# Gated cross-attention and sign-weight MLP block in raw Bass: hand-written semaphores, four 512-row chunks, next chunk's attention interleaved with the current MLP

A Trainium2 kernel in raw Bass, reviewed for correctness before it was run.

## The reference

~~~python
import numpy as np
import jax
import jax.numpy as jnp
def _softmax(x, axis=-1):
    return jax.nn.softmax(x, axis=axis)
def _gelu(x):
    return jax.nn.gelu(x, approximate=True)
def _silu(x):
    return jax.nn.silu(x)
def _sigmoid(x):
    return jax.nn.sigmoid(x)
def _layernorm(x, axis=-1, eps=1e-05):
    m = jnp.mean(x, axis=axis, keepdims=True)
    v = jnp.var(x, axis=axis, keepdims=True)
    return (x - m) / jnp.sqrt(v + eps)
def _scatter_add(tgt, idx, src, axis=0):
    return tgt.at[idx].add(src)
def _segment_sum(src, seg, n):
    return jax.ops.segment_sum(src, seg, n)
kernel_name = 'mk_flamingo_gated_d1_seqx_r4_97c036'
def setup_inputs(seed: int=0):
    np.random.seed(seed)
    _w = jnp.asarray
    def _rec_inputs():
        import jax
        import jax.numpy as jnp
        _rk = jax.random.key(seed)
        x = 7.22e-05 + 1 * jax.random.normal(jax.random.fold_in(_rk, 1), (2, 1024, 256), jnp.float32)
        _lenS = 1024 - jax.random.randint(jax.random.fold_in(_rk, 7), (2,), 0, max(1, 1024 // 4) + 1, jnp.int32)
        _lenS2 = 77 - jax.random.randint(jax.random.fold_in(_rk, 8), (2,), 0, max(1, 77 // 4) + 1, jnp.int32)
        _ctx_1024P = jax.random.normal(jax.random.fold_in(_rk, 11), (2, 16, 256), jnp.float32)
        _ctx_1024c = jax.random.dirichlet(jax.random.fold_in(_rk, 511), 0.3 * jnp.ones((16,), jnp.float32), (2, 77))
        _ctx_1024t = jnp.einsum('bsk,bkd->bsd', _ctx_1024c, _ctx_1024P)
        _ctx_1024t = _ctx_1024t * jax.lax.rsqrt(jnp.mean(jnp.square(_ctx_1024t)) + 1e-12) * 0.953939
        ctx_1024 = 4.13588e-05 + 0.999923 * (_ctx_1024t + 0.3 * jax.random.normal(jax.random.fold_in(_rk, 611), (2, 77, 256), jnp.float32))
        _validS = jnp.arange(1024)[None, :] < _lenS[:, None]
        _validS2 = jnp.arange(77)[None, :] < _lenS2[:, None]
        _causal = jnp.tril(jnp.ones((1024, 1024), dtype=bool))
        mask_BxS2_bk0 = jnp.logical_not(jnp.broadcast_to(_validS2[:, :], (2, 77)))
        _g = jax.random.normal(jax.random.fold_in(_rk, 9001), (2, 1), jnp.float32)
        _g = jnp.sign(_g) * jnp.maximum(jnp.abs(_g), 1.0) + (_g == 0) * 1.0
        g_xattn = _g[0]
        g_ffn = _g[1]
        return (x, ctx_1024, mask_BxS2_bk0, g_xattn, g_ffn)
    x, ctx_1024, mask_BxS2_bk0, g_xattn, g_ffn = _rec_inputs()
    def _L0_xattn_setup():
        import jax, jax.numpy as jnp
        import numpy as np
        B, LQ, LK = (4, 512, 512)
        DQ = DK = DV = DH = 256
        def _xavier(key, shape):
            fan_out, fan_in = shape
            bound = float(np.sqrt(6.0 / (fan_in + fan_out)))
            return jax.random.uniform(key, shape, jnp.float32, -bound, bound)
        key = jax.random.key(seed)
        ks = jax.random.split(key, 6)
        query = jax.random.normal(ks[0], (B, LQ, DQ), jnp.float32)
        k_in = jax.random.normal(ks[1], (B, LK, DK), jnp.float32)
        key_mask = jax.random.randint(ks[2], (B, LK), 0, 2).astype(bool)
        Wk = _xavier(ks[3], (2 * DH, DK))
        bk = jnp.zeros((2 * DH,), jnp.float32)
        Wq = _xavier(ks[4], (DH, DQ))
        bq = jnp.zeros((DH,), jnp.float32)
        Wfc = _xavier(ks[5], (DV, DH))
        bfc = jnp.zeros((DV,), jnp.float32)
        return {'query': query, 'key': k_in, 'key_mask': key_mask, 'Wq': Wq, 'bq': bq, 'Wk': Wk, 'bk': bk, 'Wfc': Wfc, 'bfc': bfc}
    _L0_xattn_all = _L0_xattn_setup()
    _L0_xattn_in = {k: v for k, v in _L0_xattn_all.items() if k in ('Wq', 'bq', 'Wk', 'bk', 'Wfc', 'bfc')}
    del _L0_xattn_all
    def _L0_ffn_setup():
        import jax, jax.numpy as jnp
        import numpy as np
        import math
        D_IN = 256
        FEATURES = (1024, 1024, 256)
        BATCH, SEQ = (8, 512)
        def _conn_dense(kernel_bool, x):
            w = jnp.where(kernel_bool, jnp.float32(1.0), jnp.float32(-1.0))
            return x @ w
        key = jax.random.key(seed)
        kx, kk0, kk1, kk2 = jax.random.split(key, 4)
        x = jax.random.normal(kx, (BATCH, SEQ, D_IN), dtype=jnp.float32)
        k0 = jax.random.randint(kk0, (2 * D_IN, FEATURES[0]), 0, 2).astype(jnp.bool_)
        k1 = jax.random.randint(kk1, (FEATURES[0], FEATURES[1]), 0, 2).astype(jnp.bool_)
        k2 = jax.random.randint(kk2, (FEATURES[1], FEATURES[2]), 0, 2).astype(jnp.bool_)
        s0 = jnp.asarray(1.0 / math.sqrt(2 * D_IN), dtype=jnp.float32)
        s1 = jnp.asarray(1.0 / math.sqrt(FEATURES[0]), dtype=jnp.float32)
        s2 = jnp.asarray(1.0 / math.sqrt(FEATURES[1]), dtype=jnp.float32)
        return {'x': x, 'k0': k0, 'k1': k1, 'k2': k2, 's0': s0, 's1': s1, 's2': s2}
    _L0_ffn_all = _L0_ffn_setup()
    _L0_ffn_in = {k: v for k, v in _L0_ffn_all.items() if k in ('k0', 'k1', 'k2', 's0', 's1', 's2')}
    del _L0_ffn_all
    return {'x': x, 'ctx_1024': ctx_1024, 'mask_BxS2_bk0': mask_BxS2_bk0, 'g_xattn': g_xattn, 'g_ffn': g_ffn, 'L0_xattn_Wq': _L0_xattn_in['Wq'], 'L0_xattn_bq': _L0_xattn_in['bq'], 'L0_xattn_Wk': _L0_xattn_in['Wk'], 'L0_xattn_bk': _L0_xattn_in['bk'], 'L0_xattn_Wfc': _L0_xattn_in['Wfc'], 'L0_xattn_bfc': _L0_xattn_in['bfc'], 'L0_ffn_k0': _L0_ffn_in['k0'], 'L0_ffn_k1': _L0_ffn_in['k1'], 'L0_ffn_k2': _L0_ffn_in['k2'], 'L0_ffn_s0': _L0_ffn_in['s0'], 'L0_ffn_s1': _L0_ffn_in['s1'], 'L0_ffn_s2': _L0_ffn_in['s2']}
def reference(x, ctx_1024, mask_BxS2_bk0, g_xattn, g_ffn, L0_xattn_Wq, L0_xattn_bq, L0_xattn_Wk, L0_xattn_bk, L0_xattn_Wfc, L0_xattn_bfc, L0_ffn_k0, L0_ffn_k1, L0_ffn_k2, L0_ffn_s0, L0_ffn_s1, L0_ffn_s2):
    import jax
    import jax.numpy as jnp
    def _L0_xattn_ref(query, key, key_mask, Wq, bq, Wk, bk, Wfc, bfc):
        import jax, jax.numpy as jnp
        import numpy as np
        B, LQ, LK = (4, 512, 512)
        DQ = DK = DV = DH = 256
        def _xavier(key, shape):
            fan_out, fan_in = shape
            bound = float(np.sqrt(6.0 / (fan_in + fan_out)))
            return jax.random.uniform(key, shape, jnp.float32, -bound, bound)
        bs, timesteps, _ = key.shape
        dim = DH
        q = query @ Wq.T + bq
        c = (key @ Wk.T + bk).reshape(bs, timesteps, 2, dim)
        k = c[:, :, 0]
        v = c[:, :, 1]
        scores = jnp.einsum('bqd,bkd->bqk', q, k)
        scores = jnp.where(key_mask[:, None, :], -jnp.inf, scores)
        attn = jax.nn.softmax(scores, axis=-1)
        out = jnp.einsum('bqk,bkd->bqd', attn, v)
        out = out @ Wfc.T + bfc
        return out
    def _L0_ffn_ref(x, k0, k1, k2, s0, s1, s2):
        import jax, jax.numpy as jnp
        import numpy as np
        import math
        D_IN = 256
        FEATURES = (1024, 1024, 256)
        BATCH, SEQ = (8, 512)
        def _conn_dense(kernel_bool, x):
            w = jnp.where(kernel_bool, jnp.float32(1.0), jnp.float32(-1.0))
            return x @ w
        h = jnp.concatenate([x, -x], axis=-1)
        h = s0 * _conn_dense(k0, h)
        h = jax.nn.relu(h) * 2
        h = s1 * _conn_dense(k1, h)
        h = jax.nn.relu(h) * 2
        h = s2 * _conn_dense(k2, h)
        return h
    x = x + jnp.tanh(g_xattn[0]) * _L0_xattn_ref(_layernorm(x, axis=-1), ctx_1024, mask_BxS2_bk0, L0_xattn_Wq, L0_xattn_bq, L0_xattn_Wk, L0_xattn_bk, L0_xattn_Wfc, L0_xattn_bfc)
    x = x + jnp.tanh(g_ffn[0]) * _L0_ffn_ref(_layernorm(x, axis=-1), L0_ffn_k0, L0_ffn_k1, L0_ffn_k2, L0_ffn_s0, L0_ffn_s1, L0_ffn_s2)
    return x
_drawn_inputs = setup_inputs
def setup_inputs(seed=0):
    import zlib
    import numpy as np
    out = dict(_drawn_inputs(seed))
    spreads = {'L0_xattn_bq': (0.0, 0.1), 'L0_xattn_bk': (0.0, 0.1), 'L0_xattn_bfc': (0.0, 0.1)}
    factors = {}
    for name, (base, spread) in spreads.items():
        noise = np.random.default_rng([zlib.crc32(name.encode()), seed]).standard_normal(out[name].shape)
        drawn = base * np.exp(spread * noise) if base else spread * noise
        out[name] = jnp.asarray(drawn.astype(out[name].dtype))
    for name, factor in factors.items():
        out[name] = (out[name] * factor).astype(out[name].dtype)
    return out
~~~

## The kernel

A first version; none has passed the check yet.

The kernel computes a gated cross-attention layer and a gated three-layer sign-weight MLP over 2048 rows, in four chunks of 512. The query projection is folded into the keys and the output projection into the values during setup, so each chunk needs only scores, softmax and one value matmul. The MLP runs in fp16, with each activation split into a high and a low half to keep near-fp32 accuracy. While the second MLP layer of one chunk runs, the attention and normalisation of the next chunk are slotted between its matmuls, with every engine synchronised by explicit semaphores.

~~~python
from contextlib import ExitStack
import numpy as np
import concourse.bass as bass
from concourse import mybir
P = 128
B, S, D, L, H = 2, 1024, 256, 77, 1024
CHUNK = 512
NC = B * S // CHUNK
CB = S // CHUNK
T = CHUNK // P
KD = D // P
KH = H // P
BL = B * L
HB = 2 * KH
NF = 4
N_SCALE = 2.0 ** 10
W0_SCALE = 2.0 ** -4
W1_SCALE = 2.0 ** -10
OUT_SCALE = 4.0 / (N_SCALE * W0_SCALE * W1_SCALE)
MASKED = -1e30
EPS = 1e-5
RSQRT_GUESS = float(0x5F3759DF)
LN_STEPS = 3 + 3 * 3
ATTEND_STEPS = 2 * LN_STEPS + 8
def flamingo_kernel(nc, x, xT, ctxT, wkT, wq, wfcT, bias_cols, bfc, mask, scalars, k0, k1, k2, out):
    f32, f16, u8, i32 = mybir.dt.float32, mybir.dt.float16, mybir.dt.uint8, mybir.dt.int32
    ALU, ACT, AX = mybir.AluOpType, mybir.ActivationFunctionType, mybir.AxisListType
    x_rows = x.rearrange("(c p t) d -> p c t d", c=NC, p=P)
    out_rows = out.rearrange("(c p t) d -> p c t d", c=NC, p=P)
    ctx = ExitStack()
    with ctx:
        def sb(name, shape, dt=f32):
            return ctx.enter_context(nc.sbuf_tensor(name, shape, dt))
        def sem(name):
            return ctx.enter_context(nc.semaphore(name))
        x_sb = sb("x_sb", [P, NC, T, D])
        xT_sb = sb("xT_sb", [P, KD, CHUNK])
        ctxT_sb = sb("ctxT_sb", [P, KD, BL])
        wkT_sb = sb("wkT_sb", [P, KD, 2 * D])
        wq_sb = sb("wq_sb", [P, KD, D])
        wfcT_sb = sb("wfcT_sb", [P, KD, D])
        cols = sb("cols", [P, 6])
        bfc_sb = sb("bfc_sb", [L, D])
        mask_sb = sb("mask_sb", [P, BL], u8)
        scal = sb("scal", [P, 5])
        k0_sb = sb("k0_sb", [P, 2 * KD, H], u8)
        k1_sb = sb("k1_sb", [P, KH, H], u8)
        k2_sb = sb("k2_sb", [P, KH, D], u8)
        W0 = sb("W0", [P, KD, H], f16)
        W0_bottom = sb("W0_bottom", [P, KD, H], f16)
        W1 = sb("W1", [P, KH, H], f16)
        W2 = sb("W2", [P, KH, D], f16)
        ident = sb("ident", [P, P])
        ones = sb("ones", [P, P])
        wq_mean = sb("wq_mean", [P, 2, KD])
        wqc = sb("wqc", [P, KD, D])
        bq_wide = sb("bq_wide", [P, KD, P])
        KT = sb("KT", [P, KD, BL])
        VT = sb("VT", [P, KD, BL])
        G = sb("G", [P, KD, NC, L])
        key_bias = sb("key_bias", [P, NC, L])
        V2 = sb("V2", [L, NC, D])
        gates = sb("gates", [P, 2])
        gate_x = sb("gate_x", [P, NC])
        all_masked = sb("all_masked", [P, 4, B])
        signs = sb("signs", [P, 3, 2])
        weight_scale = sb("weight_scale", [P, 5])
        out_gate = sb("out_gate", [P, 3])
        stats = sb("stats", [P, T, 6])
        mean_var = sb("mean_var", [P, T, 2])
        rs_var = sb("rs_var", [P, T])
        rs_half = sb("rs_half", [P, T], i32)
        rs_y = sb("rs_y", [P, 4, T])
        rs_t = sb("rs_t", [P, 2, T])
        rstd_q = sb("rstd_q", [P, T])
        scores = sb("scores", [P, T, L])
        neg_max = sb("neg_max", [P, T])
        probs = sb("probs", [P, T, L])
        prob_sum = sb("prob_sum", [P, T])
        row_scale = sb("row_scale", [P, 2, T])
        probsT = sb("probsT", [L, CHUNK])
        xn = sb("xn", [P, T, D])
        nT = [sb(f"nT_{h}", [P, KD, CHUNK], f16) for h in ("hi", "lo")]
        h1 = [sb(f"h1_{h}", [P, KH, CHUNK], f16) for h in ("hi", "lo")]
        h2 = [sb(f"h2_{h}", [P, KH, CHUNK], f16) for h in ("hi", "lo")]
        hid = [ctx.enter_context(nc.psum_tensor(f"hid{i}", [P, 512], f32)) for i in range(NF)]
        aux = [ctx.enter_context(nc.psum_tensor(f"aux{i}", [P, 512], f32)) for i in range(4)]
        ps_K, ps_V, ps_G, ps_qb = (h[:, 0:BL * n].rearrange("p (a b) -> p a b", a=n)
                                   for h, n in zip(hid, (KD, KD, KD, 1)))
        ps_V2 = aux[2]
        ps_scores = aux[0][:, 0:T * L].rearrange("p (t l) -> p t l", t=T)
        ps_probsT = aux[1]
        ps_nT = aux[0:2]
        ps_rows = [aux[2 + t // 2][:, (t % 2) * D:(t % 2 + 1) * D] for t in range(T)]
        ctx_in, wk_in, wq_in, wfc_in = sem("ctx_in"), sem("wk_in"), sem("wq_in"), sem("wfc_in")
        cols_in, scal_in, mask_in, bfc_in = sem("cols_in"), sem("scal_in"), sem("mask_in"), sem("bfc_in")
        x_in = [sem(f"x_in{c}") for c in range(NC)]
        xT_in = sem("xT_in")
        k0_in, k1_in, k2_in = sem("k0_in"), [sem(f"k1_in{i}") for i in range(2)], sem("k2_in")
        ident_step = sem("ident_step")
        ones_set = sem("ones_set")
        setup_step = sem("setup_step")
        wqc_done, bq_wide_done = sem("wqc_done"), sem("bq_wide_done")
        kv_mm = sem("kv_mm")
        KT_done, VT_done, G_done, V2_done = sem("KT_done"), sem("VT_done"), sem("G_done"), sem("V2_done")
        gates_done, weight_scale_done = sem("gates_done"), sem("weight_scale_done")
        W0_bottom_done, W0_done, W1_done, W2_done = (sem("W0_bottom_done"), sem("W0_done"),
                                                     sem("W1_done"), sem("W2_done"))
        attend_step = sem("attend_step")
        scores_mm, neg_max_done, probs_done = sem("scores_mm"), sem("neg_max_done"), sem("probs_done")
        probsT_mm, probsT_done, values_mm = sem("probsT_mm"), sem("probsT_done"), sem("values_mm")
        xn_done, nT_mm, nT_hi_done, nT_lo_done = (sem("xn_done"), sem("nT_mm"), sem("nT_hi_done"),
                                                  sem("nT_lo_done"))
        hidden_mm, hi_done, lo_done = sem("hidden_mm"), sem("hi_done"), sem("lo_done")
        rows_mm, rows_done = sem("rows_mm"), sem("rows_done")
        stored = sem("stored")
        block = ctx.enter_context(nc.Block())
        @block.sync
        def _(sp):
            sp.dma_start(ctxT_sb[:], ctxT).then_inc(ctx_in, 16)
            sp.dma_start(wkT_sb[:, :, 0:D], wkT[:, :, 0:D]).then_inc(wk_in, 16)
            sp.dma_start(xT_sb[:], xT[:, 0]).then_inc(xT_in, 16)
            sp.dma_start(x_sb[:, 0], x_rows[:, 0]).then_inc(x_in[0], 16)
            sp.dma_start(wkT_sb[:, :, D:2 * D], wkT[:, :, D:2 * D]).then_inc(wk_in, 16)
            sp.dma_start(wfcT_sb[:], wfcT).then_inc(wfc_in, 16)
            for i in range(2):
                half = slice(i * KH // 2, (i + 1) * KH // 2)
                sp.dma_start(k1_sb[:, half], k1[:, half]).then_inc(k1_in[i], 16)
            sp.dma_start(k2_sb[:], k2).then_inc(k2_in, 16)
            for c in range(1, NC):
                sp.dma_start(x_sb[:, c], x_rows[:, c]).then_inc(x_in[c], 16)
            with sp.Fori(0, NC - 1) as c:
                sp.wait_ge(scores_mm, c + 1)
                sp.dma_start(xT_sb[:], xT[:, bass.ds(c + 1, 1)]).then_inc(xT_in, 16)
                sp.wait_ge(rows_done, T * c + T)
                sp.dma_start(out_rows[:, bass.ds(c, 1)], x_sb[:, bass.ds(c, 1)]).then_inc(stored, 16)
            for t in range(T):
                sp.wait_ge(rows_done, T * (NC - 1) + t + 1)
                sp.dma_start(out_rows[:, NC - 1, t], x_sb[:, NC - 1, t]).then_inc(stored, 16)
            sp.wait_ge(stored, 16 * (NC - 1 + T))
        @block.gpsimd
        def _(pool):
            nc.gpsimd.memset(ones[:], 1.0).then_inc(ones_set, 1)
            nc.gpsimd.memset(ident[:], 0.0).then_inc(ident_step, 1)
            pool.wait_ge(ident_step, 1)
            nc.gpsimd.affine_select(out=ident[:], in_=ident[:], compare_op=ALU.not_equal, fill=1.0, base=0,
                                    pattern=[[-1, P]], channel_multiplier=1).then_inc(ident_step, 1)
            pool.wait_ge(weight_scale_done, 1)
            for k in range(KH):
                if k % (KH // 2) == 0:
                    pool.wait_ge(k1_in[k // (KH // 2)], 16)
                nc.gpsimd.tensor_scalar(W1[:, k], k1_sb[:, k], weight_scale[:, 2:3], weight_scale[:, 3:4],
                                        ALU.mult, ALU.add).then_inc(W1_done, 1)
            pool.wait_ge(k2_in, 16)
            nc.gpsimd.tensor_scalar(W2[:], k2_sb[:], 2.0, -1.0, ALU.mult, ALU.add).then_inc(W2_done, 1)
        @block.scalar
        def _(act):
            act.dma_start(wq_sb[:], wq).then_inc(wq_in, 16)
            act.dma_start(cols[:], bias_cols).then_inc(cols_in, 16)
            act.dma_start(scal[:], scalars.partition_broadcast(P)).then_inc(scal_in, 16)
            act.dma_start(mask_sb[:], mask.partition_broadcast(P)).then_inc(mask_in, 16)
            act.dma_start(bfc_sb[:], bfc.partition_broadcast(L)).then_inc(bfc_in, 16)
            act.dma_start(k0_sb[:], k0).then_inc(k0_in, 16)
            act.preload_act_table(ACT.Exp)
            def exponentials(c):
                act.wait_ge(neg_max_done, c + 1)
                for t in range(T):
                    nc.scalar.activation(probs[:, t], scores[:, t], ACT.Exp, bias=neg_max[:, t:t + 1], scale=1.0,
                                         accum_out=prob_sum[:, t:t + 1]).then_inc(probs_done, 1)
            def copy_probsT(c):
                act.wait_ge(probsT_mm, c + 1)
                nc.scalar.activation(probsT[:], ps_probsT[0:L, :], ACT.Copy).then_inc(probsT_done, 1)
            def split_hi(c):
                for k in range(KD):
                    act.wait_ge(nT_mm, KD * c + k + 1)
                    nc.scalar.activation(nT[0][:, k], ps_nT[k][:, :], ACT.Copy, scale=N_SCALE).then_inc(nT_hi_done, 1)
            def mlp(c, attend_next):
                for n in range(HB):
                    h = (h1, h2)[n // KH][0]
                    act.wait_ge(hidden_mm, HB * c + n + 1)
                    nc.scalar.activation(h[:, n % KH], hid[n % NF][:, :], ACT.Relu).then_inc(hi_done, 1)
                    if attend_next and n == 10:
                        exponentials(c + 1)
                    if attend_next and n == 11:
                        copy_probsT(c + 1)
                    if attend_next and n == 14:
                        split_hi(c + 1)
            act.wait_ge(cols_in, 16)
            act.wait_ge(kv_mm, 1)
            for m in range(KD):
                nc.scalar.activation(KT[:, m], ps_K[:, m], ACT.Identity, bias=cols[:, m:m + 1]).then_inc(KT_done, 1)
            act.wait_ge(scal_in, 16)
            nc.scalar.activation(gates[:], scal[:, 0:2], ACT.Tanh).then_inc(gates_done, 1)
            act.wait_ge(kv_mm, 2)
            for b in range(B):
                for i in range(CB):
                    nc.scalar.activation(G[:, :, b * CB + i], ps_G[:, :, b * L:(b + 1) * L],
                                         ACT.Copy).then_inc(G_done, 1)
            act.wait_ge(kv_mm, 4)
            for m in range(KD):
                nc.scalar.activation(VT[:, m], ps_V[:, m], ACT.Identity,
                                     bias=cols[:, KD + m:KD + m + 1]).then_inc(VT_done, 1)
            act.wait_ge(k0_in, 16)
            act.wait_ge(weight_scale_done, 1)
            nc.scalar.activation(W0_bottom[:], k0_sb[:, KD:2 * KD], ACT.Copy,
                                 scale=weight_scale[:, 1:2]).then_inc(W0_bottom_done, 1)
            exponentials(0)
            copy_probsT(0)
            split_hi(0)
            with act.Fori(0, NC - 1) as c:
                mlp(c, True)
            mlp(NC - 1, False)
        @block.vector
        def _(dve):
            V = nc.vector
            def rsqrt_rows(base, dst):
                V.tensor_scalar(rs_var[:], mean_var[:, :, 1], EPS, None, ALU.add).then_inc(attend_step, 1)
                dve.wait_ge(attend_step, base + 1)
                V.tensor_scalar(rs_half[:], rs_var[:].bitcast(i32), 1, None,
                                ALU.logical_shift_right).then_inc(attend_step, 1)
                dve.wait_ge(attend_step, base + 2)
                V.tensor_scalar(rs_y[:, 0].bitcast(i32), rs_half[:], -1.0, RSQRT_GUESS,
                                ALU.mult, ALU.add).then_inc(attend_step, 1)
                for i in range(3):
                    y = rs_y[:, i]
                    dve.wait_ge(attend_step, base + 3 * i + 3)
                    V.tensor_tensor(rs_t[:, 0], y, y, ALU.mult).then_inc(attend_step, 1)
                    dve.wait_ge(attend_step, base + 3 * i + 4)
                    V.scalar_tensor_tensor(rs_t[:, 1], rs_t[:, 0], -0.5, rs_var[:],
                                           ALU.mult, ALU.mult).then_inc(attend_step, 1)
                    dve.wait_ge(attend_step, base + 3 * i + 5)
                    V.scalar_tensor_tensor(dst if i == 2 else rs_y[:, i + 1], rs_t[:, 1], 1.5, y,
                                           ALU.add, ALU.mult).then_inc(attend_step, 1)
            def rows_of(c, t):
                return x_sb[:, c, t] if isinstance(c, int) else x_sb[:, bass.ds(c, 1), t]
            def query_rstd(c):
                base = ATTEND_STEPS * c
                for t in range(T):
                    last = V.bn_stats(stats[:, t], rows_of(c, t))
                last.then_inc(attend_step, 1)
                dve.wait_ge(attend_step, base + 1)
                for t in range(T):
                    last = V.bn_aggr(mean_var[:, t], stats[:, t])
                last.then_inc(attend_step, 1)
                dve.wait_ge(attend_step, base + 2)
                rsqrt_rows(base + 2, rstd_q[:])
            def softmax_max(c):
                base = ATTEND_STEPS * c + 2 + LN_STEPS
                dve.wait_ge(attend_step, base)
                dve.wait_ge(scores_mm, c + 1)
                bias = key_bias[:, c] if isinstance(c, int) else key_bias[:, bass.ds(c, 1)]
                for t in range(T):
                    last = V.scalar_tensor_tensor(scores[:, t], ps_scores[:, t], rstd_q[:, t:t + 1], bias,
                                                  ALU.mult, ALU.add)
                last.then_inc(attend_step, 1)
                dve.wait_ge(attend_step, base + 1)
                V.reduce_max(neg_max[:], scores[:], AX.X, negate=True).then_inc(neg_max_done, 1)
            def residual_and_norm(c):
                base = ATTEND_STEPS * c + 3 + LN_STEPS
                dve.wait_ge(probs_done, T * c + T)
                V.reciprocal(row_scale[:, 0], prob_sum[:]).then_inc(attend_step, 1)
                dve.wait_ge(attend_step, base + 1)
                gate = gate_x[:, c:c + 1] if isinstance(c, int) else gate_x[:, bass.ds(c, 1)]
                V.tensor_scalar(row_scale[:, 1], row_scale[:, 0], gate, None, ALU.mult).then_inc(attend_step, 1)
                dve.wait_ge(attend_step, base + 2)
                for t in range(T):
                    dve.wait_ge(values_mm, T * c + t + 1)
                    last = V.scalar_tensor_tensor(rows_of(c, t), ps_rows[t], row_scale[:, 1, t:t + 1], rows_of(c, t),
                                                  ALU.mult, ALU.add)
                last.then_inc(attend_step, 1)
                dve.wait_ge(attend_step, base + 3)
                for t in range(T):
                    last = V.bn_stats(stats[:, t], rows_of(c, t))
                last.then_inc(attend_step, 1)
                dve.wait_ge(attend_step, base + 4)
                for t in range(T):
                    last = V.bn_aggr(mean_var[:, t], stats[:, t])
                last.then_inc(attend_step, 1)
                dve.wait_ge(attend_step, base + 5)
                rsqrt_rows(base + 5, row_scale[:, 0])
                dve.wait_ge(attend_step, base + 5 + LN_STEPS)
                for t in range(T):
                    V.tensor_scalar(xn[:, t], rows_of(c, t), mean_var[:, t, 0:1], row_scale[:, 0, t:t + 1],
                                    ALU.subtract, ALU.mult).then_inc(xn_done, 1)
            def split_lo(c):
                for k in range(KD):
                    dve.wait_ge(nT_hi_done, KD * c + k + 1)
                    V.scalar_tensor_tensor(nT[1][:, k], ps_nT[k][:, :], N_SCALE, nT[0][:, k],
                                           ALU.mult, ALU.subtract).then_inc(nT_lo_done, 1)
            def mlp(c, attend_next):
                for n in range(HB):
                    hi, lo = (h1, h2)[n // KH]
                    dve.wait_ge(hi_done, HB * c + n + 1)
                    V.scalar_tensor_tensor(lo[:, n % KH], hid[n % NF][:, :], 0.0, hi[:, n % KH],
                                           ALU.max, ALU.subtract).then_inc(lo_done, 1)
                    if attend_next and n == 8:
                        query_rstd(c + 1)
                    if attend_next and n == 9:
                        softmax_max(c + 1)
                    if attend_next and n == 12:
                        residual_and_norm(c + 1)
                    if attend_next and n == 14:
                        split_lo(c + 1)
                for t in range(T):
                    dve.wait_ge(rows_mm, T * c + t + 1)
                    V.scalar_tensor_tensor(rows_of(c, t), ps_rows[t], out_gate[:, 2:3], rows_of(c, t),
                                           ALU.mult, ALU.add).then_inc(rows_done, 1)
            dve.wait_ge(scal_in, 16)
            V.tensor_scalar(signs[:, 0], scal[:, 2:4], 0.0, None, ALU.is_lt).then_inc(setup_step, 1)
            dve.wait_ge(setup_step, 1)
            V.scalar_tensor_tensor(signs[:, 1], scal[:, 2:4], 0.0, signs[:, 0],
                                   ALU.is_gt, ALU.subtract).then_inc(setup_step, 1)
            dve.wait_ge(setup_step, 2)
            V.tensor_scalar(weight_scale[:, 0:1], signs[:, 1, 0:1], 2 * W0_SCALE, None, ALU.mult)
            V.tensor_scalar(weight_scale[:, 1:2], signs[:, 1, 0:1], -2 * W0_SCALE, None, ALU.mult)
            V.tensor_scalar(weight_scale[:, 2:3], signs[:, 1, 1:2], 2 * W1_SCALE, None, ALU.mult)
            V.tensor_scalar(weight_scale[:, 3:4], signs[:, 1, 1:2], -W1_SCALE, None,
                            ALU.mult).then_inc(weight_scale_done, 1)
            V.tensor_tensor(signs[:, 2], signs[:, 1], scal[:, 2:4], ALU.mult).then_inc(setup_step, 1)
            dve.wait_ge(setup_step, 3)
            V.scalar_tensor_tensor(out_gate[:, 0:1], signs[:, 2, 0:1], OUT_SCALE, signs[:, 2, 1:2],
                                   ALU.mult, ALU.mult).then_inc(setup_step, 1)
            dve.wait_ge(setup_step, 4)
            V.tensor_tensor(out_gate[:, 1:2], out_gate[:, 0:1], scal[:, 4:5], ALU.mult).then_inc(setup_step, 1)
            dve.wait_ge(wq_in, 16)
            V.reduce_sum(wq_mean[:, 0], wq_sb[:], AX.X).then_inc(setup_step, 1)
            dve.wait_ge(setup_step, 6)
            V.tensor_scalar(wq_mean[:, 1], wq_mean[:, 0], -1.0 / D, None, ALU.mult).then_inc(setup_step, 1)
            dve.wait_ge(setup_step, 7)
            for k in range(KD):
                V.tensor_scalar(wqc[:, k], wq_sb[:, k], wq_mean[:, 1, k:k + 1], None,
                                ALU.add).then_inc(wqc_done, 1)
            dve.wait_ge(cols_in, 16)
            dve.wait_ge(ones_set, 1)
            for k in range(KD):
                V.tensor_scalar(bq_wide[:, k], ones[:], cols[:, 2 * KD + k:2 * KD + k + 1], None,
                                ALU.mult).then_inc(bq_wide_done, 1)
            dve.wait_ge(mask_in, 16)
            V.tensor_reduce(all_masked[:, 0], mask_sb[:].rearrange("p (b l) -> p b l", b=B), AX.X,
                            ALU.min).then_inc(setup_step, 1)
            dve.wait_ge(setup_step, 8)
            V.tensor_scalar(all_masked[:, 1], all_masked[:, 0], -1.0, 1.0, ALU.mult, ALU.add).then_inc(setup_step, 1)
            dve.wait_ge(setup_step, 9)
            V.reciprocal(all_masked[:, 2], all_masked[:, 1]).then_inc(setup_step, 1)
            dve.wait_ge(setup_step, 10)
            V.tensor_tensor(all_masked[:, 3], all_masked[:, 2], all_masked[:, 2], ALU.subtract).then_inc(setup_step, 1)
            dve.wait_ge(setup_step, 11)
            dve.wait_ge(gates_done, 1)
            for c in range(NC):
                V.tensor_tensor(gate_x[:, c:c + 1], all_masked[:, 3, c // CB:c // CB + 1], gates[:, 0:1], ALU.add)
            V.tensor_tensor(out_gate[:, 2:3], out_gate[:, 1:2], gates[:, 1:2], ALU.mult).then_inc(setup_step, 1)
            dve.wait_ge(x_in[0], 16)
            query_rstd(0)
            dve.wait_ge(kv_mm, 3)
            for c in range(NC):
                keys = slice(c // CB * L, (c // CB + 1) * L)
                last = V.scalar_tensor_tensor(key_bias[:, c], mask_sb[:, keys], MASKED, ps_qb[:, 0, keys],
                                              ALU.mult, ALU.add)
            last.then_inc(setup_step, 1)
            dve.wait_ge(setup_step, 13)
            softmax_max(0)
            dve.wait_ge(bfc_in, 16)
            dve.wait_ge(kv_mm, 5)
            for c in range(NC):
                V.tensor_tensor(V2[:, c], ps_V2[0:L, c // CB * D:(c // CB + 1) * D], bfc_sb[:],
                                ALU.add).then_inc(V2_done, 1)
            dve.wait_ge(W0_bottom_done, 1)
            V.scalar_tensor_tensor(W0[:], k0_sb[:, 0:KD], weight_scale[:, 0:1], W0_bottom[:],
                                   ALU.mult, ALU.add).then_inc(W0_done, 1)
            residual_and_norm(0)
            split_lo(0)
            for c in range(1, NC):
                dve.wait_ge(x_in[c], 16)
            with dve.Fori(0, NC - 1) as c:
                mlp(c, True)
            mlp(NC - 1, False)
        @block.tensor
        def _(pe):
            def query_scores(c):
                pe.wait_ge(xT_in, 16 * c + 16)
                for t in range(T):
                    for k in range(KD):
                        g = G[:, k, c] if isinstance(c, int) else G[:, k, bass.ds(c, 1)]
                        last = nc.tensor.matmul(ps_scores[:, t], xT_sb[:, k, t * P:(t + 1) * P], g,
                                                start=(k == 0), stop=(k == KD - 1))
                last.then_inc(scores_mm, 1)
            def transpose_probs(c):
                for t in range(T):
                    pe.wait_ge(probs_done, T * c + t + 1)
                    last = nc.tensor.transpose(ps_probsT[0:L, t * P:(t + 1) * P], probs[:, t], ident[:])
                last.then_inc(probsT_mm, 1)
            def attend_values(c):
                pe.wait_ge(probsT_done, c + 1)
                v2 = V2[:, c] if isinstance(c, int) else V2[:, bass.ds(c, 1)]
                for t in range(T):
                    nc.tensor.matmul(ps_rows[t][:, :], probsT[:, t * P:(t + 1) * P], v2,
                                     start=True, stop=True).then_inc(values_mm, 1)
            def transpose_xn(c):
                pe.wait_ge(xn_done, T * c + T)
                for k in range(KD):
                    for t in range(T):
                        last = nc.tensor.transpose(ps_nT[k][:, t * P:(t + 1) * P], xn[:, t, k * P:(k + 1) * P],
                                                   ident[:])
                    last.then_inc(nT_mm, 1)
            def mlp(c, attend_next):
                pe.wait_ge(nT_lo_done, KD * c + KD)
                for m in range(KH):
                    if m >= NF:
                        pe.wait_ge(lo_done, HB * c + m - NF + 1)
                    for k in range(KD):
                        for half in range(2):
                            last = nc.tensor.matmul(hid[m % NF][:, :], W0[:, k, m * P:(m + 1) * P], nT[half][:, k],
                                                    start=(k == 0 and half == 0), stop=(k == KD - 1 and half == 1))
                    last.then_inc(hidden_mm, 1)
                for m in range(KH):
                    if attend_next and m == 1:
                        query_scores(c + 1)
                    if attend_next and m == 4:
                        transpose_probs(c + 1)
                    if attend_next and m == 5:
                        attend_values(c + 1)
                    if attend_next and m == 7:
                        transpose_xn(c + 1)
                    if m > 0:
                        pe.wait_ge(lo_done, HB * c + KH + m - NF + 1)
                    for k in range(KH):
                        if m == 0:
                            pe.wait_ge(lo_done, HB * c + max(k + 1, KH - NF + 1))
                        if isinstance(c, int) and c == 0 and m == 0:
                            pe.wait_ge(W1_done, k + 1)
                        for half in range(2):
                            last = nc.tensor.matmul(hid[m % NF][:, :], W1[:, k, m * P:(m + 1) * P], h1[half][:, k],
                                                    start=(k == 0 and half == 0), stop=(k == KH - 1 and half == 1))
                    last.then_inc(hidden_mm, 1)
                for t in range(T):
                    for k in range(KH):
                        if t == 0:
                            pe.wait_ge(lo_done, HB * c + KH + k + 1)
                        for half in range(2):
                            last = nc.tensor.matmul(ps_rows[t][:, :], h2[half][:, k, t * P:(t + 1) * P], W2[:, k],
                                                    start=(k == 0 and half == 0), stop=(k == KH - 1 and half == 1))
                    last.then_inc(rows_mm, 1)
            pe.wait_ge(ctx_in, 16)
            pe.wait_ge(wk_in, 16)
            for m in range(KD):
                for k in range(KD):
                    last = nc.tensor.matmul(ps_K[:, m], wkT_sb[:, k, m * P:(m + 1) * P], ctxT_sb[:, k],
                                            start=(k == 0), stop=(k == KD - 1))
            last.then_inc(kv_mm, 1)
            pe.wait_ge(wqc_done, KD)
            pe.wait_ge(KT_done, KD)
            for m in range(KD):
                for k in range(KD):
                    last = nc.tensor.matmul(ps_G[:, m], wqc[:, k, m * P:(m + 1) * P], KT[:, k],
                                            start=(k == 0), stop=(k == KD - 1))
            last.then_inc(kv_mm, 1)
            pe.wait_ge(bq_wide_done, KD)
            for k in range(KD):
                last = nc.tensor.matmul(ps_qb[:, 0], bq_wide[:, k], KT[:, k], start=(k == 0), stop=(k == KD - 1))
            last.then_inc(kv_mm, 1)
            pe.wait_ge(wk_in, 32)
            for m in range(KD):
                for k in range(KD):
                    last = nc.tensor.matmul(ps_V[:, m], wkT_sb[:, k, D + m * P:D + (m + 1) * P], ctxT_sb[:, k],
                                            start=(k == 0), stop=(k == KD - 1))
            last.then_inc(kv_mm, 1)
            pe.wait_ge(G_done, NC)
            query_scores(0)
            pe.wait_ge(wfc_in, 16)
            pe.wait_ge(VT_done, KD)
            for b in range(B):
                for k in range(KD):
                    last = nc.tensor.matmul(ps_V2[0:L, b * D:(b + 1) * D], VT[:, k, b * L:(b + 1) * L], wfcT_sb[:, k],
                                            start=(k == 0), stop=(k == KD - 1))
            last.then_inc(kv_mm, 1)
            pe.wait_ge(ident_step, 2)
            transpose_probs(0)
            pe.wait_ge(V2_done, NC)
            attend_values(0)
            transpose_xn(0)
            pe.wait_ge(W0_done, 1)
            pe.wait_ge(W1_done, KH)
            pe.wait_ge(W2_done, 1)
            with pe.Fori(0, NC - 1) as c:
                mlp(c, True)
            mlp(NC - 1, False)
def kernel(**inputs):
    import concourse.bacc as bacc
    from concourse.bass_utils import run_bass_kernel_spmd
    a = {name: np.asarray(v) for name, v in inputs.items()}
    def tiles(m):
        return np.ascontiguousarray(m.reshape(m.shape[0] // P, P, m.shape[1]).transpose(1, 0, 2))
    x = a["x"].reshape(B * S, D)
    arrays = {
        "x": x,
        "xT": x.reshape(NC, P, T, KD, P).transpose(4, 0, 3, 2, 1).reshape(P, NC, KD, CHUNK),
        "ctxT": tiles(a["ctx_1024"].reshape(BL, D).T),
        "wkT": tiles(a["L0_xattn_Wk"].T),
        "wq": tiles(a["L0_xattn_Wq"]),
        "wfcT": tiles(a["L0_xattn_Wfc"].T),
        "bias_cols": np.concatenate([a["L0_xattn_bk"].reshape(-1, P).T, a["L0_xattn_bq"].reshape(-1, P).T], 1),
        "bfc": a["L0_xattn_bfc"],
        "mask": a["mask_BxS2_bk0"].reshape(BL).view(np.uint8),
        "scalars": np.concatenate([a[n].reshape(1) for n in
                                   ("g_xattn", "g_ffn", "L0_ffn_s0", "L0_ffn_s1", "L0_ffn_s2")]),
        "k0": tiles(a["L0_ffn_k0"].view(np.uint8)),
        "k1": tiles(a["L0_ffn_k1"].view(np.uint8)),
        "k2": tiles(a["L0_ffn_k2"].view(np.uint8)),
    }
    arrays = {n: np.ascontiguousarray(v) for n, v in arrays.items()}
    nc = bacc.Bacc("TRN2", target_bir_lowering=False, num_devices=1)
    args = [nc.dram_tensor(n, v.shape, mybir.dt.from_np(v.dtype), kind="ExternalInput").ap()
            for n, v in arrays.items()]
    out = nc.dram_tensor("out", (B * S, D), mybir.dt.float32, kind="ExternalOutput").ap()
    flamingo_kernel(nc, *args, out)
    r = run_bass_kernel_spmd(nc, [arrays], core_ids=[0])
    return r.results[0]["out"].reshape(B, S, D)
~~~

## The check

The check is the build for the chip, then a run in the instruction-level simulator with its race detector on. The run must end, and the outputs must be finite and agree with the reference within bounds. The ways it can end:

A. it passes
B. a data race: two accesses to the same memory (SBUF, PSUM or DRAM) that nothing orders, a PSUM bank conflict among them
C. a semaphore race: a wait that different increments can meet, or an increment or clear that is not ordered with a wait and can change what the wait sees
D. deadlock or hang: instructions wait on each other for ever, whether the build finds the cycle, the simulator stops, or the run times out
E. NaN or inf turns up in an output or on the way
F. wrong values: finite, but they differ from the reference by more than the check allows
G. a read of memory that was never written or still holds another tile's data, or an access out of bounds
H. the build refuses the kernel: no space, an operand or instruction that the hardware rules do not allow, or a check of the builder such as low-precision accumulation
I. the chip stops the program with an error

## The review, before the run

**Space.** SBUF use is about 131 KiB per partition. PSUM is exactly eight banks, `hid` 4 and `aux` 4. About 50 semaphores are used. All fit.

**DVE step counts.** `rsqrt_rows` makes 3 + 9 = 12 increments. A chunk makes 2 + 12 + 1 + 5 + 12 = 32, which equals `ATTEND_STEPS`, and every `base` offset agrees. `setup_step` reaches 13, as waited.

**MLP banks.** For m >= 4, the wait `HB * c + m - NF + 1` frees the bank's previous user. At layer 2, m = 0, the `max(k + 1, 5)` covers the layer-1 use of `hid[0]`. The next chunk starts after `lo_done` reaches 16(c+1). DVE reads a bank only after ACT's `hi_done`. Safe.

**Reused SBUF.** `h1`, `h2`, `nT`, `probs`, `probsT`, `scores`, `xn` and `xT_sb` are each rewritten only behind a semaphore that follows their last reader. Safe.

**Deadlock.** The interleave was followed at n = 8, 9, 10, 11, 12 and 14 against m = 1, 4, 5 and 7. Each PE insertion precedes the matmul group whose consumers need it. No cycle was found. SP's `rows_done` wait delays the xT load but closes no loop.

**Layouts and numerics.** The row order `(c p t)` matches `xT`, and centring `wq` replaces mean subtraction. `OUT_SCALE` is 4/2^-4 = 64, which matches the scale products. Scaled activations stay far below fp16's maximum. At least 58 keys are unmasked, so `all_masked` gives 0 and no NaN. Every tile is written before it is read.

**Doubtful: `wk_in`.** Two SP loads increment one semaphore: `wkT_sb[:, :, 0:D]` and, three DMAs later, `wkT_sb[:, :, D:2 * D]`, each by 16. Nothing makes SP wait between them, so both can be in flight.

PE runs `pe.wait_ge(wk_in, 16)` before the K matmuls and `pe.wait_ge(wk_in, 32)` before V. Only 32 has a unique meaning. The Trainium skill's page on DMA says a DMA's count is made of increments from engines that finish independently, that completion is not FIFO per issuing engine, and that one semaphore shared by two DMAs in flight can reach 16 with the first still incomplete. For example, 12 increments from the first half and 4 from the second satisfy the wait, and PE then reads K weights that have not landed.

The neighbouring code avoids this: `k1_in` is two semaphores and `x_in` four. `xT_in` is shared, but each later load waits on `scores_mm`. `stored` is waited on only at its total. The `wk_in` wait comes at the very start, so a semaphore check meets it first.

**Doubtful: `ps_rows`.** Tiles t = 0 and 1 share `aux[2]`, and t = 2 and 3 share `aux[3]`. `attend_values` increments `values_mm` per t. DVE therefore starts reading columns 0:256 of `aux[2]` at count T*c + 1, while PE writes columns 256:512 of the same bank.

The `rows_mm` loop at the end of `mlp` has the same pattern, with sixteen matmuls still to land in the bank. The columns are disjoint, but the Trainium skill's PSUM page says PE writes and VectorE accesses collide by bank and quadrant, not by address. No line orders the two. This is a second independent fault, reached later in the run.

**Builder risk.** `xT_sb[:]` is [128, 2, 512], while `xT[:, bass.ds(c + 1, 1)]` keeps a size-1 dimension. `bn_stats` and `scalar_tensor_tensor` take similar operands in the loop. `gate_x[:, bass.ds(c, 1)]` is a pointer scalar at a register offset. A strict builder could refuse any of these.

The least trusted place is `pe.wait_ge(wk_in, 16)`. The half-bank sharing in `ps_rows` comes next.

Chances: A 6%, B 30%, C 46%, D 2%, E 2%, F 2%, G 1%, H 10%, I 1%.

Forecast: C

## The result

The version failed with a semaphore race.

~~~text
SemaphoreRace: PE (I-819) waits for semaphore $101 wk_in >= 16, which can be met by SP (I-53) (incremented it to 16) and also by SP (I-56) (incremented it to 32): on hardware the wait may pass after either.
~~~

## The repair

A later version passed the same check. Against the failing version:

~~~diff
--- before.py
+++ after.py
@@ -12,6 +12,7 @@
 KH = H // P
 BL = B * L
 HB = 2 * KH
+TB = 512 // D
 NF = 4
 N_SCALE = 2.0 ** 10
 W0_SCALE = 2.0 ** -4
@@ -72,6 +73,7 @@
         rs_half = sb("rs_half", [P, T], i32)
         rs_y = sb("rs_y", [P, 4, T])
         rs_t = sb("rs_t", [P, 2, T])
+        wait_bearer = sb("wait_bearer", [P, 1])
         rstd_q = sb("rstd_q", [P, T])
         scores = sb("scores", [P, T, L])
         neg_max = sb("neg_max", [P, T])
@@ -91,8 +93,8 @@
         ps_scores = aux[0][:, 0:T * L].rearrange("p (t l) -> p t l", t=T)
         ps_probsT = aux[1]
         ps_nT = aux[0:2]
-        ps_rows = [aux[2 + t // 2][:, (t % 2) * D:(t % 2 + 1) * D] for t in range(T)]
-        ctx_in, wk_in, wq_in, wfc_in = sem("ctx_in"), sem("wk_in"), sem("wq_in"), sem("wfc_in")
+        ps_rows = [aux[2 + t // TB][:, (t % TB) * D:(t % TB + 1) * D] for t in range(T)]
+        ctx_in, wk_in, wv_in, wq_in, wfc_in = sem("ctx_in"), sem("wk_in"), sem("wv_in"), sem("wq_in"), sem("wfc_in")
         cols_in, scal_in, mask_in, bfc_in = sem("cols_in"), sem("scal_in"), sem("mask_in"), sem("bfc_in")
         x_in = [sem(f"x_in{c}") for c in range(NC)]
         xT_in = sem("xT_in")
@@ -121,7 +123,7 @@
             sp.dma_start(wkT_sb[:, :, 0:D], wkT[:, :, 0:D]).then_inc(wk_in, 16)
             sp.dma_start(xT_sb[:], xT[:, 0]).then_inc(xT_in, 16)
             sp.dma_start(x_sb[:, 0], x_rows[:, 0]).then_inc(x_in[0], 16)
-            sp.dma_start(wkT_sb[:, :, D:2 * D], wkT[:, :, D:2 * D]).then_inc(wk_in, 16)
+            sp.dma_start(wkT_sb[:, :, D:2 * D], wkT[:, :, D:2 * D]).then_inc(wv_in, 16)
             sp.dma_start(wfcT_sb[:], wfcT).then_inc(wfc_in, 16)
             for i in range(2):
                 half = slice(i * KH // 2, (i + 1) * KH // 2)
@@ -239,6 +241,7 @@
                     last = V.bn_stats(stats[:, t], rows_of(c, t))
                 last.then_inc(attend_step, 1)
                 dve.wait_ge(attend_step, base + 1)
+                V.tensor_copy(wait_bearer[:], scal[:, 0:1])
                 for t in range(T):
                     last = V.bn_aggr(mean_var[:, t], stats[:, t])
                 last.then_inc(attend_step, 1)
@@ -264,15 +267,18 @@
                 V.tensor_scalar(row_scale[:, 1], row_scale[:, 0], gate, None, ALU.mult).then_inc(attend_step, 1)
                 dve.wait_ge(attend_step, base + 2)
                 for t in range(T):
-                    dve.wait_ge(values_mm, T * c + t + 1)
+                    if t % TB == 0:
+                        dve.wait_ge(values_mm, T // TB * c + t // TB + 1)
                     last = V.scalar_tensor_tensor(rows_of(c, t), ps_rows[t], row_scale[:, 1, t:t + 1], rows_of(c, t),
                                                   ALU.mult, ALU.add)
                 last.then_inc(attend_step, 1)
                 dve.wait_ge(attend_step, base + 3)
+                V.tensor_copy(wait_bearer[:], scal[:, 0:1])
                 for t in range(T):
                     last = V.bn_stats(stats[:, t], rows_of(c, t))
                 last.then_inc(attend_step, 1)
                 dve.wait_ge(attend_step, base + 4)
+                V.tensor_copy(wait_bearer[:], scal[:, 0:1])
                 for t in range(T):
                     last = V.bn_aggr(mean_var[:, t], stats[:, t])
                 last.then_inc(attend_step, 1)
@@ -302,7 +308,8 @@
                     if attend_next and n == 14:
                         split_lo(c + 1)
                 for t in range(T):
-                    dve.wait_ge(rows_mm, T * c + t + 1)
+                    if t % TB == 0:
+                        dve.wait_ge(rows_mm, T // TB * c + t // TB + 1)
                     V.scalar_tensor_tensor(rows_of(c, t), ps_rows[t], out_gate[:, 2:3], rows_of(c, t),
                                            ALU.mult, ALU.add).then_inc(rows_done, 1)
             dve.wait_ge(scal_in, 16)
@@ -393,8 +400,10 @@
                 pe.wait_ge(probsT_done, c + 1)
                 v2 = V2[:, c] if isinstance(c, int) else V2[:, bass.ds(c, 1)]
                 for t in range(T):
-                    nc.tensor.matmul(ps_rows[t][:, :], probsT[:, t * P:(t + 1) * P], v2,
-                                     start=True, stop=True).then_inc(values_mm, 1)
+                    last = nc.tensor.matmul(ps_rows[t][:, :], probsT[:, t * P:(t + 1) * P], v2,
+                                            start=True, stop=True)
+                    if t % TB == TB - 1:
+                        last.then_inc(values_mm, 1)
             def transpose_xn(c):
                 pe.wait_ge(xn_done, T * c + T)
                 for k in range(KD):
@@ -439,7 +448,8 @@
                         for half in range(2):
                             last = nc.tensor.matmul(ps_rows[t][:, :], h2[half][:, k, t * P:(t + 1) * P], W2[:, k],
                                                     start=(k == 0 and half == 0), stop=(k == KH - 1 and half == 1))
-                    last.then_inc(rows_mm, 1)
+                    if t % TB == TB - 1:
+                        last.then_inc(rows_mm, 1)
             pe.wait_ge(ctx_in, 16)
             pe.wait_ge(wk_in, 16)
             for m in range(KD):
@@ -458,7 +468,7 @@
             for k in range(KD):
                 last = nc.tensor.matmul(ps_qb[:, 0], bq_wide[:, k], KT[:, k], start=(k == 0), stop=(k == KD - 1))
             last.then_inc(kv_mm, 1)
-            pe.wait_ge(wk_in, 32)
+            pe.wait_ge(wv_in, 16)
             for m in range(KD):
                 for k in range(KD):
                     last = nc.tensor.matmul(ps_V[:, m], wkT_sb[:, k, D + m * P:D + (m + 1) * P], ctxT_sb[:, k],
@@ -500,12 +510,12 @@
         "wfcT": tiles(a["L0_xattn_Wfc"].T),
         "bias_cols": np.concatenate([a["L0_xattn_bk"].reshape(-1, P).T, a["L0_xattn_bq"].reshape(-1, P).T], 1),
         "bfc": a["L0_xattn_bfc"],
-        "mask": a["mask_BxS2_bk0"].reshape(BL).view(np.uint8),
+        "mask": a["mask_BxS2_bk0"].reshape(BL),
         "scalars": np.concatenate([a[n].reshape(1) for n in
                                    ("g_xattn", "g_ffn", "L0_ffn_s0", "L0_ffn_s1", "L0_ffn_s2")]),
-        "k0": tiles(a["L0_ffn_k0"].view(np.uint8)),
-        "k1": tiles(a["L0_ffn_k1"].view(np.uint8)),
-        "k2": tiles(a["L0_ffn_k2"].view(np.uint8)),
+        "k0": tiles(a["L0_ffn_k0"]),
+        "k1": tiles(a["L0_ffn_k1"]),
+        "k2": tiles(a["L0_ffn_k2"]),
     }
     arrays = {n: np.ascontiguousarray(v) for n, v in arrays.items()}
     nc = bacc.Bacc("TRN2", target_bir_lowering=False, num_devices=1)
~~~

## Which parts matter

Each of these was run through the same check:

- only the part of the repair at lines 15 to 75 (from `NF = 4`) of the failing version: failed with a semaphore race, as before
- the repair without its part at lines 242 to 267 (from `for t in range(T):`) of the failing version: deadlocked ("DeadlockException: Deadlock detected! / simulate(): machine quiescent with 35 timeline(s) still parked — deadlock: /   core 0 I-1506: parked on SemWait { wait: SyncWait { sync_type: semaphore, id: 96, ant_name: Some("barrier_Pool_Activation_PE_DVE_SP_gather"), wait_mode: sem_ge_imm, wait_value: Some(4), wait_reg: None }, receive_overhead_ns: 8 }")
- the repair without its part at lines 272 to 276 (from `for t in range(T):`) of the failing version: passed the check
- the repair without its part at lines 305 to 397 (from `dve.wait_ge(rows_mm, T * c + t + 1)`) of the failing version: failed with a data race ("PsumBankConflict: PSUM bank conflict (core 0): DVE READ(aux2) and the earlier PE WRITE(aux2) both use PSUM bank 6, partitions 0-31, and nothing orders them: the earlier instruction is PE instruction #32 and engine DVE is only synchronized with PE instructions through #31. Two engines may not access one 2048-byte PSUM bank within the same 32-partition quadrant at the same time, reads included and whether or not their bytes overlap (here partitions 0-127 on PE and 0-127 on DVE): the bank is one single-ported RAM per partition and the hardware does not arbi")
- the repair without its part at lines 442 to 508 (from `last.then_inc(rows_mm, 1)`) of the failing version: deadlocked ("DeadlockException: Deadlock detected! / simulate(): machine quiescent with 28 timeline(s) still parked — deadlock: /   core 0 I-146: parked on SemWait { wait: SyncWait { sync_type: semaphore, id: 123, ant_name: Some("kv_mm"), wait_mode: sem_ge_imm, wait_value: Some(4), wait_reg: None }, receive_overhead_ns: 8 }")

## Why

**The fault.** Two DMAs on SP increment one semaphore. `sp.dma_start(wkT_sb[:, :, 0:D], wkT[:, :, 0:D]).then_inc(wk_in, 16)` loads the key half. Three DMAs later, the load of `wkT_sb[:, :, D:2 * D]` adds another 16 to `wk_in`. SP waits for nothing between them, so both can be in flight together.

PE runs `pe.wait_ge(wk_in, 16)` before the K matmuls. The value 16 does not identify the key half. Increments from the later load can supply part of it, or it can be passed with the count already at 32.

The tool says this: the wait "can be met by SP (I-53) (incremented it to 16) and also by SP (I-56) (incremented it to 32)". The numbers differ by three, as the two loads do in the SP block. The later `pe.wait_ge(wk_in, 32)` is the full total and has one meaning; the tool names only the wait for 16.

**What removes it.** The repair adds `wv_in`. The value half increments it, and PE waits `pe.wait_ge(wv_in, 16)` before the V matmuls. Each of the two semaphores then has one DMA, and 16 means that this DMA has fully landed. That is a cure, because the wait now states the real dependency.

Increment and wait must move together. Without the part at lines 442 to 508, the value half increments `wv_in` while PE still has `pe.wait_ge(wk_in, 32)`. `wk_in` stops at 16. On PE that wait stands before the V matmuls, whose last one makes the fourth `kv_mm` increment. On ACT, `act.wait_ge(kv_mm, 4)` stands before the `VT` copies, so ACT waits for PE. The printed wait, `kv_mm` with value 4, agrees.

**A second fault behind the first.** `ps_rows` puts two row tiles in one PSUM bank, while PE signals after each tile. Without the part at lines 305 to 397, `attend_values` keeps the per-tile increment while DVE already waits only once per bank, and the run ends in a bank conflict on `aux2`.

The numbers can be counted in PE code order: 4 K, 4 G, 2 query-bias, 4 V, 8 score and 4 V2 matmuls, then 4 transposes, make 30. Instruction #31 is then the value matmul for t = 0 and #32 that for t = 1. DVE was synchronised through #31 and read the bank that #32 writes. In chunk 0 the failing version lets DVE start at the same count of 1. The `TB` lines cure this by signalling once per bank.

Those changes are paired too. Without the part at lines 242 to 267, DVE waits for `values_mm` up to 4 in chunk 0, but PE increments it only twice there. DVE stops at 3 in `residual_and_norm(0)`. PE, after `attend_values(0)`, waits in `transpose_xn(0)` for `xn_done`, which DVE increments later. The run deadlocked; its printed line names only a barrier, so this chain comes from counting.

**What is not enough, and what is not needed.** The part at lines 15 to 75 alone, `TB` and the `wait_bearer` buffer, failed as before. The two `wait_bearer` copies in `residual_and_norm` are not needed, since the check passed without lines 272 to 276.

**Not settled.** The `wait_bearer` copy in `query_rstd` was only removed together with the `values_mm` wait. The dropped `.view(np.uint8)` calls were never tested separately. The split of `wk_in` alone was not run; the counting above predicts it would clear this message and expose the `aux2` conflict. The `rows_mm` pairing follows the same pattern, but no run shows it conflicting by itself.

## On a chip

Yes, it could do harm: PE could start the K matmuls before all of the key half of `wkT_sb` has landed, giving wrong keys. This rests on the Trainium skill's page on DMA bandwidth and descriptors, which reports partitions read stale on trn2 when two DMAs in flight shared a semaphore; no run here was on a chip.

## The review in hindsight

The review named the fault and chose the right letter. The deciding step was counting the two SP loads on `wk_in` and seeing that "Only 32 has a unique meaning". It then tested the other shared semaphores against the same rule: `xT_in`, whose later loads wait on `scores_mm`, and `stored`, waited on only at its total. Neither was changed by the repair, which passed.

It also put the two faults in the right order: "The `wk_in` wait comes at the very start, so a semaphore check meets it first." Its second suspicion, the half-bank sharing in `ps_rows`, was confirmed for `attend_values` by the run that left the per-tile increment in place.

The builder doubt turned out empty: the operands it listed stand unchanged in the version that passed.

## What to carry to other kernels

When two DMAs increment one semaphore, accept an intermediate wait value only if the later DMA is issued after that wait has been met, or after its issuer has waited for the earlier DMA; otherwise give each load its own semaphore or wait for the total. When a semaphore is split or its increments are thinned out, change every increment and every wait together: of the three half-done versions here, two deadlocked and one ended in a bank conflict. Signal a PSUM bank when PE has finished with the whole bank, because disjoint columns do not keep a reader and PE's next write apart.
